# A change to a kernel

A Trainium2 kernel in raw Bass for eight cores. Each change is traced through the code before it is run; then its result is given, and at the end why.

## The inputs

From the reference program:

~~~python
kernel_name = 'mk_seq_postln_d1_jaxref_1024_168f1f'
def setup_inputs(seed: int = 0):
    np.random.seed(seed)
    _w = jnp.asarray
    def _L0_attn_setup():
        import jax, jax.numpy as jnp
        import numpy as np
        EMBED_DIM = 1024
        NUM_HEADS = 16
        HEAD_DIM = EMBED_DIM // NUM_HEADS
        def _kernel_exp(x):
            return jnp.exp(x - jnp.max(x, axis=-1, keepdims=True))
        key = jax.random.key(seed)
        ks = jax.random.split(key, 9)
        s = 1.0 / np.sqrt(EMBED_DIM)
        inp = {'x': jax.random.normal(ks[0], (4, 8192, EMBED_DIM), dtype=jnp.float32)}
        for i, name in enumerate(['q', 'k', 'v', 'o']):
            inp[f'W{name}'] = jax.random.uniform(ks[1 + 2 * i], (EMBED_DIM, EMBED_DIM), jnp.float32, -s, s)
            inp[f'b{name}'] = jax.random.uniform(ks[2 + 2 * i], (EMBED_DIM,), jnp.float32, -s, s)
        return inp
    _L0_attn_in = _L0_attn_setup()
    def _L0_ffn_setup():
        import jax, jax.numpy as jnp
        import numpy as np
        EPS = 1e-05
        def _quantize(W):
            gamma = jnp.mean(jnp.abs(W))
            return jnp.clip(jnp.round(W / (gamma + EPS)), -1.0, 1.0)
        key = jax.random.key(seed)
        k_x, k_w1, k_b1, k_w2, k_b2 = jax.random.split(key, 5)
        n_embd = 1024
        d_ff = 4 * n_embd
        B, S = (4, 4096)
        bound1 = 1.0 / np.sqrt(n_embd)
        bound2 = 1.0 / np.sqrt(d_ff)
        x = jax.random.normal(k_x, (B, S, n_embd), dtype=jnp.float32)
        W1 = jax.random.uniform(k_w1, (d_ff, n_embd), jnp.float32, -bound1, bound1)
        b1 = jax.random.uniform(k_b1, (d_ff,), jnp.float32, -bound1, bound1)
        W2 = jax.random.uniform(k_w2, (n_embd, d_ff), jnp.float32, -bound2, bound2)
        b2 = jax.random.uniform(k_b2, (n_embd,), jnp.float32, -bound2, bound2)
        return {'x': x, 'W1': W1, 'b1': b1, 'W2': W2, 'b2': b2}
    _L0_ffn_in = _L0_ffn_setup()
    _d = {
        "L0_attn_x": _L0_attn_in["x"],
        "L0_attn_Wq": _L0_attn_in["Wq"],
        "L0_attn_bq": _L0_attn_in["bq"],
        "L0_attn_Wk": _L0_attn_in["Wk"],
        "L0_attn_bk": _L0_attn_in["bk"],
        "L0_attn_Wv": _L0_attn_in["Wv"],
        "L0_attn_bv": _L0_attn_in["bv"],
        "L0_attn_Wo": _L0_attn_in["Wo"],
        "L0_attn_bo": _L0_attn_in["bo"],
        "L0_ffn_W1": _L0_ffn_in["W1"],
        "L0_ffn_b1": _L0_ffn_in["b1"],
        "L0_ffn_W2": _L0_ffn_in["W2"],
        "L0_ffn_b2": _L0_ffn_in["b2"],
    }
    _x0 = _d["L0_attn_x"]
    _d["L0_attn_x"] = jax.random.normal(jax.random.fold_in(jax.random.key(seed), 1), (16, 2048, 1024), dtype=_x0.dtype)
    del _x0
    return _d
~~~

## The kernel

This version passes the check below. Parts that the changes do not touch are left out, as marked.

~~~python
import numpy as np
import concourse.bass as bass
import concourse.mybir as mybir
from concourse.bass_utils import run_bass_kernel_spmd
from concourse.alu_op_type import AluOpType
F32 = mybir.dt.float32
BF16 = mybir.dt.bfloat16
F16 = mybir.dt.float16
F8 = mybir.dt.float8e4
AF = mybir.ActivationFunctionType
AX = mybir.AxisListType
OP = AluOpType
NCORES = 8
NSEQ = 2
S = 2048
D = 1024
# ... lines 17 to 26 left out
NS = 8
# ... lines 28 to 38 left out
AT_W = 1376
AT_WV = AT_W + 57344
AT_X = AT_WV + 57344
AT_KV = AT_X + 31744
# ... lines 43 to 82 left out
def gams(m, slot):
# ... lines 84 to 88 left out
    if m >= NS:
# ... lines 90 to 103 left out
def build_program():
# ... lines 105 to 129 left out
    def stack(at, end, specs):
        got, open_ = {}, []
        if at:
            g = nc.sbuf_tensor(f"pad{at}_{specs[0][0]}", [128, at // 4], F32)
            g.__enter__()
            open_.append(g)
        size = at
        for name, shape, dt in specs:
            g = nc.sbuf_tensor(name, shape, dt)
            got[name] = g.__enter__()
            open_.append(g)
            size += -(-int(np.prod(shape[1:])) * {F32: 4, BF16: 2, F16: 2, F8: 1}[dt] // 32) * 32
        assert size <= end, (specs[0][0], size, end)
        for g in reversed(open_):
            g.__exit__(None, None, None)
        return got
    def two(m, name):
        return [m[name + "0"], m[name + "1"]]
    m = stack(AT_COM, AT_W, [("ident", [128, 128], F32), ("b1_c", [128, F4C], F32), ("db1", [128, NJ], F32),
                              ("thr", [128, 4], F32), ("gsum2", [2, 1], F32), ("epsc", [128, 1], F32),
                              ("ksrow", [8, 128], F32), ("bmx", [1, 1], F32), ("hs", [128, 2], F32)])
    ident, b1_c, db1, thr, gsum2, epsc, ksrow, bmx, hs = (
        m[n] for n in ("ident", "b1_c", "db1", "thr", "gsum2", "epsc", "ksrow", "bmx", "hs"))
    m = stack(AT_X, AT_KV, [("xa0", [128, NP, 128], F32), ("xb0", [128, NP, 128], F32),
                            ("xa1", [128, NP, 128], F32), ("xb1", [128, NP, 128], F32)] +
              [(f"xS{i}", [128, 4, 128], F32) for i in (1, 2, 3, 4)] + [("xlo", [128, 7, 4, 128], BF16)])
    xa, xb, xlo = two(m, "xa"), two(m, "xb"), m["xlo"]
    xS1, xS2, xS3, xS4 = (m[f"xS{i}"] for i in (1, 2, 3, 4))
    m = stack(AT_KV, AT_RA, [("kv0", [128, 8 * 129], F32), ("kv1", [128, 8 * 129], F32)])
    kvacc = two(m, "kv")
    def x_hi(w, i):
        if i in (0, 4):
            return cut(xa[w % 2], "p c (t two) -> p c t two")[:, i:i + 4, :, 1]
        if i == 5:
            return cut(xb[w % 2], "p c (t two) -> p c t two")[:, 4:8, :, 1]
        return cut({1: xS2, 2: xS3, 3: xS1, 6: xS4}[i], "p c (t two) -> p c t two")[:, :, :, 1]
    wkT_ = stack(AT_W, AT_WV, [("wkT_", [128, 7, 2, 4, 512], BF16)])["wkT_"]
    wvT_ = stack(AT_WV, AT_X, [("wvT_", [128, 7, 2, 4, 512], BF16)])["wvT_"]
    wbuf = {}
    for at, n in ((AT_WV + 8192, "q22"), (AT_WV + 24576, "q11"), (AT_WV + 40960, "q21")):
        m = stack(at, AT_X, [(f"wk{n}{p}", [128, 2, 512], F32) for p in (0, 1)])
        for p in (0, 1):
            wbuf["k", p, n] = m[f"wk{n}{p}"]
    m = stack(AT_RA, SB_END, [("kk0", [128, D], F32), ("kk1", [128, D], F32),
                              ("vp0", [128, 8 * 129], F32), ("vp1", [128, 8 * 129], F32),
                              ("bk_r", [128, D], F32), ("u2k", [128, 512], F32), ("u3k", [128, 512], F32),
                              ("u2v", [128, 512], F32), ("u3v", [128, 512], F32),
                              ("nmk0", [128, H], F32), ("nmk1", [128, H], F32), ("absps", [128, 80], F32),
                              ("wsl0", [128, D], F32), ("wsl1", [128, D], F32), ("scr0", [128, D], F8),
                              ("qout0", [128, 8, 512], F8), ("wring", [128, 4, 2, 512], BF16),
                              ("wt1", [128, 512], F32), ("wt2", [128, 512], F32)])
    kk, vp, nmk, wsl = two(m, "kk"), two(m, "vp"), two(m, "nmk"), two(m, "wsl")
    bk_r, u2k, u3k, u2v, u3v, absps = (m[n] for n in ("bk_r", "u2k", "u3k", "u2v", "u3v", "absps"))
    scr0, wring, wt1, wt2 = (m[n] for n in ("scr0", "wring", "wt1", "wt2"))
    qout = [m["qout0"]]
    at_wsl = AT_RA + 8192 + 8256 + 4096 + 8192 + 128 + 320
    m = stack(AT_RA + 8192 + 8256 + 4096, at_wsl, [("wkq120", [128, 2, 512], F32), ("wkq121", [128, 2, 512], F32)])
    wbuf["k", 0, "q12"], wbuf["k", 1, "q12"] = m["wkq120"], m["wkq121"]
    m = stack(at_wsl, SB_END, [(f"wv{n}0", [128, 2, 512], F32) for n in W_RAW] +
              [("wvq111", [128, 2, 512], F32), ("wvq121", [128, 2, 512], F32), ("xk", [128, 4, 128], BF16)])
    for n in W_RAW:
        wbuf["v", 0, n] = m[f"wv{n}0"]
    wbuf["v", 1, "q11"], wbuf["v", 1, "q12"], xk = m["wvq111"], m["wvq121"], m["xk"]
    wbuf["v", 1, "q21"] = stack(AT_KV, AT_RA, [("wvq211", [128, 2, 512], F32)])["wvq211"]
    wbuf["v", 1, "q22"] = stack(AT_KV + 4128, AT_RA, [("wvq221", [128, 2, 512], F32)])["wvq221"]
    wagain = {"q12": wbuf["v", 0, "q11"], "q22": wbuf["v", 0, "q22"], "q21": wbuf["v", 0, "q21"]}
    for w in "kv":
        for p in (0, 1):
            for t, n in (("t1", "q11"), ("t3", "q12"), ("t2", "q22"), ("n4", "q21")):
                wbuf[w, p, t] = wagain[n] if w == "v" and p and n != "q11" else wbuf[w, p, n]
    gsl = [stack(AT_KV + 4128, AT_RA, [("gsl0", [128, D], F32)])["gsl0"],
           stack(at_wsl + 8192 + 1024, SB_END, [("gsl1", [128, D], F32)])["gsl1"],
           stack(at_wsl + 20480, SB_END, [("gsl2", [128, D], F32)])["gsl2"]]
    m = stack(at_wsl + 8192 + 1024 + 4096, SB_END, [("bv_r", [128, D], F32), ("qout1", [128, 8, 512], F8)])
    bv_r = m["bv_r"]
    qout.append(m["qout1"])
    wqT_ = stack(AT_W, AT_WV, [("wqT_", [128, 7, 2, 4, 512], BF16)])["wqT_"]
    m = stack(AT_WV, AT_X, [("wo0", [128, 2, D], BF16), ("wo1", [128, 2, D], BF16),
                            ("qb0", [128, D], F32), ("qb1", [128, D], F32),
# ... lines 209 to 214 stand in the diff
                              ("qTl0", [128, NP, 128], BF16), ("qTl1", [128, NP, 128], BF16),
                              ("bo_r", [128, D], F32), ("xt0", [128, D], F32), ("xt1", [128, D], F32),
                              ("x10", [128, D], F32), ("x11", [128, D], F32),
                              ("x1T0", [128, NP, 128], F32), ("x1T1", [128, NP, 128], F32),
                              ("kvTh", [128, NP, 128], BF16), ("kvTl", [128, NP, 128], BF16),
                              ("junk", [128, D], BF16), ("nma0", [128, H], F32), ("nma1", [128, H], F32),
                              ("den0", [128, H], F32), ("den1", [128, H], F32), ("lnt", [128, 16], F32)])
    bq_r, ksrep, bo_r, u2q, u3q = (m[n] for n in ("bq_r", "ksrep", "bo_r", "u2q", "u3q"))
    qTh, qTl, xt, x1, x1T, nm, den = (two(m, n) for n in ("qTh", "qTl", "xt", "x1", "x1T", "nma", "den"))
    kvTh, kvTl, junk, lnt = (m[n] for n in ("kvTh", "kvTl", "junk", "lnt"))
    m = stack(AT_RA + 32768, SB_END, [(f"wox{i}", [128, 2, D], BF16) for i in range(4)])
    wox = [m[f"wox{i}"] for i in range(4)]
    m = stack(AT_KV, AT_RA, [("wok0", [128, 2, D], BF16), ("wok1", [128, 2, D], BF16)])
    wok = two(m, "wok")
    def wo_at(si, pr):
        if si == 0:
            return wox[pr - 2] if 2 <= pr < 6 else wo[pr % 2]
        return (wo[0], wo[1], wok[0], wok[1])[pr % 4]
    m = stack(AT_W, AT_B1, [("xq0", [128, 4, 256], F32), ("xq1", [128, 4, 256], F32),
                             ("xq2", [128, 4, 256], F32), ("xq3", [128, 4, 256], F32),
                             ("tT1", [128, 4, 256], F32), ("tT2", [128, 4, 256], F32),
                             ("tT3", [128, 4, 256], F32), ("tN4", [128, 4, 256], F32),
                             ("boph0", [128, 7, 4, 256], BF16), ("bopl0", [128, 7, 4, 256], F16),
                             ("s1p0", [128, 256], F32), ("s1p1", [128, 256], F32),
                             ("u2p0", [128, 256], F32), ("u2p1", [128, 256], F32)])
    xq = [m[f"xq{i}"] for i in range(4)]
    tT1, tT2, tT3, tN4 = m["tT1"], m["tT2"], m["tT3"], m["tN4"]
    boph, bopl, s1p, u2p = [m["boph0"]], [m["bopl0"]], two(m, "s1p"), two(m, "u2p")
    m = stack(AT_B1, AT_RB, [("w1s", [128, NJ, 7, 4, 128], F8),
                               ("u3p0", [128, 256], F32), ("u3p1", [128, 256], F32)])
    w1s, u3p = m["w1s"], two(m, "u3p")
    m = stack(AT_RB, SB_END, [(f"st{q}{b}", [128, 2, 4, 128], F32) for q in (11, 12, 21, 22) for b in (0, 1)] +
              [("boph1", [128, 7, 4, 256], BF16), ("bopl1", [128, 7, 4, 256], F16),
               ("vsl0", [128, D], F32), ("vsl1", [128, D], F32),
               ("vout0", [128, 8, 512], F8), ("vout1", [128, 8, 512], F8), ("vscr", [128, D], F8)])
    st11, st12, st21, st22 = (two(m, f"st{q}") for q in (11, 12, 21, 22))
    boph.append(m["boph1"])
    bopl.append(m["bopl1"])
    vsl, vout, vscr = two(m, "vsl"), two(m, "vout"), m["vscr"]
    at_bop1 = AT_RB + 32768
    at_vsl = at_bop1 + 28672
    m = stack(AT_W, AT_W + 61440, [("fA11", [128, NJ, 128], F32), ("fA21", [128, NJ, 128], F32),
                                     ("fA220", [128, NJ, 128], F32), ("fS1", [128, NJ, 128], F32),
                                     ("fS2", [128, NJ, 128], F32), ("fS3", [128, NJ, 128], F32),
                                     ("lA11", [128, NJ, 128], F16), ("lS2", [128, NJ, 128], F16),
                                     ("lS1", [128, NJ, 128], F16)])
    fA11, fA21, fA22, fS1, fS2, fS3 = m["fA11"], m["fA21"], [m["fA220"]], m["fS1"], m["fS2"], m["fS3"]
    lA11, lS2, lS1 = m["lA11"], m["lS2"], m["lS1"]
    m = stack(AT_B1, AT_B1 + 57344, [("w2b", [128, 5, NJ, 512], F8), ("fA12", [128, NJ, 128], F32),
                                     ("fS4", [128, NJ, 128], F32)])
    w2b, fA12, fS4 = m["w2b"], m["fA12"], m["fS4"]
    m = stack(AT_B1 + 57344, AT_RB, [("junk2", [128, D], BF16), ("lS3", [128, NJ, 128], F16),
                                       ("lnt2", [128, 16], F32)])
    junk2, lS3, lnt2 = m["junk2"], m["lS3"], m["lnt2"]
    m = stack(AT_RB, at_bop1, [("ra0", [128, D], F32), ("ra1", [128, D], F32),
                                 ("rb0", [128, D], F32), ("rb1", [128, D], F32),
                                 ("fA221", [128, NJ, 128], F32),
                                 ("lA12", [128, NJ, 128], F16), ("lS4", [128, NJ, 128], F16)])
    ra, rb, lA12, lS4 = two(m, "ra"), two(m, "rb"), m["lA12"], m["lS4"]
    fA22.append(m["fA221"])
    m = stack(at_bop1, at_vsl, [("lA22", [128, NJ, 128], F16), ("s1u0", [128, 512], F32), ("s1u1", [128, 512], F32),
# ... lines 276 to 279 left out
    w2a = stack(at_vsl, SB_END, [("w2a", [128, 2, NJ, 512], F8)])["w2a"]
# ... lines 281 to 301 left out
    d_wo6, d_gsl = mk("d_wo6"), mks("d_gsl", 2)
# ... lines 303 to 311 left out
    t_kvt, t_m, t_qtr, t_o, t_x1 = mk("t_kvt"), mk("t_m"), mk("t_qtr"), mk("t_o"), mk("t_x1")
# ... lines 313 to 323 left out
    v_kvt, v_ml, v_qd, v_qn, v_qTl = (mk(f"v_{n}") for n in ("kvt", "ml", "qd", "qn", "qTl"))
# ... lines 325 to 375 left out
    def sync_program(e):
        def load_x(w):
            si, i = divmod(w % NM, NS)
# ... lines 379 to 401 left out
        def load_wo(si, prs):
            for pr in prs:
                if si == 0 and pr >= 6:
                    e.wait_ge(t_m, 2 * (pr - 5))
                elif si == 1 and pr < 2:
                    e.wait_ge(t_m, 2 * (pr + 7))
                elif si == 1 and pr < 4:
                    e.wait_ge(t_kvt, 4)
                elif si == 1:
                    e.wait_ge(t_m, 16 + 2 * (pr - 3))
# ... lines 412 to 487 left out
        for m in range(NM):
            if m >= 1:
                load_x(m + 1)
            if m == NS:
# ... lines 492 to 500 left out
            if m >= NS:
                for q in range(4 * (m - NS) + 2, min(4 * (m - NS) + 6, 2 * NJ)):
# ... lines 503 to 536 left out
        for n in range(NM):
# ... lines 538 to 546 left out
            if n == NS:
                load_wo(1, range(4, NP))
            if n == NS - 1:
# ... lines 550 to 617 left out
    def tensor_program(e):
# ... lines 619 to 668 left out
        def v_product(m, i):
# ... lines 670 to 674 left out
            elif i == 3 and m > 2:
                e.wait_ge(v_ve, n_ve(m - 1, 5))
                if m == NS:
# ... lines 678 to 720 left out
        def k_sums(si):
            e.wait_ge(v_kva, 24 * (si + 1))
            e.wait_ge(v_ve, n_ve(NS * (si + 1) - 1, 5))
# ... lines 724 to 741 left out
        def merged(si, ks):
            e.wait_ge(v_kvt, 2 * si + 2)
            for k in ks:
                pr, hf = divmod(k, 2)
                n = 16 * si + k
                if si and k in (0, 2):
                    e.wait_ge(v_o, 4 * (NS - 1) + k + 2)
                elif si and k == 8:
                    e.wait_ge(s_x1T, 4 * NS)
# ... lines 751 to 764 left out
                e.matmul(bank[:, :], kvTl[:, pr, :], wo_at(si, pr)[:, 0, cols], start=False, stop=True).then_inc(t_m, 1)
        def q_transposed(n, r):
# ... lines 767 to 771 left out
            elif n == NS:
# ... lines 773 to 784 left out
        def o_proj(n, r):
            si = n // NS
# ... lines 787 to 792 left out
            for c in range(NP):
                if n % NS == 0 and c in (0, NP - 1):
# ... lines 795 to 808 left out
        def x1_transposed(n, r, banks):
# ... lines 810 to 812 left out
            for rr in range(2):
                for k in range(4):
                    c = 4 * rr + k
                    last = e.transpose(banks[rr][:, k * 128:(k + 1) * 128],
                                       x1[r][:, c * 128:(c + 1) * 128], ident[:])
# ... lines 818 to 906 left out
        for m in range(1, NM):
            for i in range(7):
# ... lines 909 to 911 left out
                if i == 3 and m == NS:
                    e.wait_ge(v_ve, n_ve(NS - 1, 5))
# ... lines 914 to 918 left out
                if i == 4 and m == NS:
# ... lines 920 to 925 left out
        for n in range(NM):
# ... lines 927 to 950 left out
            if n == NS + 1:
# ... lines 952 to 957 left out
            if n == NS:
# ... lines 959 to 970 left out
    def scalar_program(e):
# ... lines 972 to 1017 left out
        def kv_hi(si):
            if si:
                e.wait_ge(t_m, 16)
# ... lines 1021 to 1028 left out
        def m_hi(si, ks):
            if si:
                e.wait_ge(t_o, 2 * NS)
            for k in ks:
                pr, hf = divmod(k, 2)
                if k == 14 and si == 0:
                    q_hi(0, 0)
                e.wait_ge(t_m, 16 * si + k + 1)
                e.activation(mh[:, pr, hf * 512:hf * 512 + 512], mbank[k % 4][:, :], AF.Identity).then_inc(s_mh, 1)
# ... lines 1038 to 1064 left out
        def q_start(n):
            e.wait_ge(t_x, 7 * (NM + n) + 1)
            if n:
                e.wait_ge(v_qe, 6 * n)
            else:
                e.wait_ge(t_kv, NM)
            e.activation(u2q[:], p0[:, :], AF.Identity).then_inc(s_qs1, 1)
# ... lines 1072 to 1074 left out
        def q_hi(n, r):
            for rr in range(2):
                e.wait_ge(t_qtr, 4 * n + 2 * r + rr + 1)
                if n:
                    e.wait_ge(t_o, 2 * (n - 1) + r + 1)
                e.activation(qTh[r][:, 4 * rr:4 * rr + 4, :].rearrange("p a b -> p (a b)"),
                             q_banks(n, r)[rr][:, :], AF.Identity).then_inc(s_qTh, 1)
# ... lines 1082 to 1094 left out
        def ln1_sum(n, b):
            k = 2 * n + b
            e.wait_ge(v_o, 2 * k + 2)
            e.activation(junk[:], x1[b][:], AF.Identity, accum_out=lnt[:, b:b + 1]).then_inc(s_ln1, 1)
        def ln1_rest(n, b):
            k = 2 * n + b
            e.wait_ge(v_ln1, 2 * k + 2)
            e.activation(junk[:], x1[b][:], AF.Square, scale=D ** -0.5, bias=lnt[:, 4 + b:5 + b],
# ... lines 1103 to 1111 left out
            e.activation(x1[b][:], x1[b][:], AF.Identity, bias=lnt[:, 12 + b:13 + b],
# ... lines 1113 to 1163 left out
                         accum_out=lnt2[:, 6:7]).then_inc(s_ln2, 1)
            e.wait_ge(v_ln2, 4 * u + 3)
            e.activation(lnt2[:, 8:10], lnt2[:, 6:8], AF.Ln).then_inc(s_ln2, 1)
            e.wait_ge(s_ln2, 8 * u + 5)
            e.activation(lnt2[:, 10:12], lnt2[:, 8:10], AF.Exp, scale=-0.5).then_inc(s_ln2, 1)
            e.wait_ge(v_ln2, 4 * u + 4)
            e.activation(rb[b][:], rb[b][:], AF.Identity, bias=lnt2[:, 13:14], scale=lnt2[:, 11:12]).then_inc(s_ln2, 1)
            e.activation(ra[b][:], ra[b][:], AF.Identity, bias=lnt2[:, 12:13], scale=lnt2[:, 10:11]).then_inc(s_ln2, 1)
        for w in "kv":
            for n in W_RAW:
                w_hi(w, 0, n)
                w_hi(w, 1, n)
        k_exp(0, 0)
        k_exp(0, 1)
        v_block(0, 0)
        v_block(0, 1)
        w_hi("k", 0, "t2")
        w_hi("k", 1, "t2")
        v_block(0, 2)
        w_hi("k", 0, "t3")
        w_hi("k", 1, "t3")
        v_block(0, 3)
        w_hi("k", 0, "t1")
        w_hi("k", 1, "t1")
        k_start(1)
        side(0, 7)
        w_hi("k", 0, "n4")
        w_hi("k", 1, "n4")
        for slot in range(4):
            side(1, slot)
        k_exp(1, 0)
        k_exp(1, 1)
        for slot in range(4, 7):
            side(1, slot)
        w_hi("v", 0, "t1")
        w_hi("v", 0, "t2")
        v_block(1, 0)
        w_hi("v", 0, "n4")
        w_hi("v", 0, "t3")
        v_block(1, 1)
        v_block(1, 2)
        v_block(1, 3)
        side(1, 7)
        for m in range(2, NM):
            side(m, 0)
            k_start(m)
            side(m, 1)
            if m == 2:
                w_hi("v", 1, "t2")
                w_hi("v", 1, "t3")
                w_hi("v", 1, "t1")
                w_hi("v", 1, "n4")
            side(m, 2)
            side(m, 3)
            k_exp(m, 0)
            v_start(m)
            k_exp(m, 1)
            side(m, 4)
            side(m, 5)
            side(m, 6)
# ... lines 1224 to 1241 stand in the diff
                x1_turned(n - 2, 0)
                x1_turned(n - 2, 1)
# ... lines 1244 to 1249 stand in the diff
                if n == NM - 1:
                    x_operand_hi(0, 0)
                ln1_rest(n - 1, 0)
            if n == 2:
                kv_hi(1)
        q_hi(NM - 1, 0)
        q_hi(NM - 1, 1)
        x_operand_hi(0, 1)
        ln1_sum(NM - 2, 1)
        ln1_rest(NM - 2, 1)
        for i in range(2, 7):
            x_operand_hi(0, i)
        x1_turned(NM - 2, 0)
        ln1_sum(NM - 1, 0)
        ln1_rest(NM - 1, 0)
        x1_turned(NM - 2, 1)
        for P in range(NPAIR):
            g, j = divmod(P, NJ)
            if P in (2, 4):
                x1_turned(NM - 1, P // 2 - 1)
            f1_start(P)
            if P == 0:
                ln1_sum(NM - 1, 1)
            elif P == 1:
                ln1_rest(NM - 1, 1)
            late = 3 if g == 0 else 0
            if g + 1 < NG and j - late in (2, 4, 6, 7, 8, 9, 10):
                x_operand_hi(g + 1, (2, 4, 6, 7, 8, 9, 10).index(j - late))
            f1_rest(P)
        for u in range(NU):
            b = u % 2
            if u:
                ln2_sums(u - 1)
            e.wait_ge(t_u, 7 * u + 1)
            if u >= 2:
                e.wait_ge(v_u, 9 * (u - 2) + 1)
            e.activation(s1u[b][:], PB[4 * b][:, :], AF.Identity).then_inc(s_us1, 1)
            if u:
                ln2_rest(u - 1)
        s, v, c = 8 * (NU - 1), 4 * (NU - 1), 9 * (NU - 1)
        e.wait_ge(v_u, c + 7)
        e.activation(junk2[:], rb[1][:], AF.Identity, accum_out=lnt2[:, 1:2]).then_inc(s_ln2, 1)
        e.wait_ge(v_ln2, v + 2)
        e.activation(junk2[:], rb[1][:], AF.Square, scale=LN2_SQ, bias=lnt2[:, 5:6],
                     accum_out=lnt2[:, 7:8]).then_inc(s_ln2, 1)
        e.wait_ge(v_ln2, v + 3)
        e.activation(lnt2[:, 9:10], lnt2[:, 7:8], AF.Ln).then_inc(s_ln2, 1)
        e.wait_ge(s_ln2, s + 3)
        e.activation(lnt2[:, 11:12], lnt2[:, 9:10], AF.Exp, scale=-0.5).then_inc(s_ln2, 1)
        e.wait_ge(v_ln2, v + 4)
        e.activation(rb[1][:], rb[1][:], AF.Identity, bias=lnt2[:, 13:14], scale=lnt2[:, 11:12]).then_inc(s_ln2, 1)
        e.wait_ge(v_u, c + 8)
        e.activation(junk2[:, 0:512], ra[1][:, 0:512], AF.Identity, accum_out=lnt2[:, 0:1]).then_inc(s_ln2, 1)
        e.wait_ge(v_ln2, v + 6)
        e.activation(junk2[:, 0:512], ra[1][:, 0:512], AF.Square, scale=LN2_SQ, bias=lnt2[:, 4:5],
                     accum_out=lnt2[:, 6:7]).then_inc(s_ln2, 1)
        e.wait_ge(v_u, c + 9)
        e.activation(junk2[:, 512:1024], ra[1][:, 512:1024], AF.Identity, accum_out=lnt2[:, 1:2]).then_inc(s_ln2, 1)
        e.wait_ge(s_ln2, s + 8)
# ... lines 1309 to 1319 left out
    def vector_program(e):
# ... lines 1321 to 1502 left out
        def side(m, slot):
# ... lines 1504 to 1522 left out
            q = 4 * (m - NS)
            if m == NS + 1:
                kv_bias(0, slot)
            if m == NS and slot >= 4:
                q1_lt(q + slot - 4)
                q1_tern(q + slot - 4)
            elif m > NS and slot % 2 == 0:
                q1_lt(q + slot // 2)
            elif m > NS:
# ... lines 1532 to 1596 left out
        def kv_add(m):
            kva = kvacc[m // NS]
            e.wait_ge(t_kv, m + 1)
            for k, (bank, n) in enumerate(((p4, 387), (p5, 387), (p6, 258))):
                dst = kva[:, 387 * k:387 * k + n]
                if m % NS == 0:
# ... lines 1603 to 1615 left out
        def ks_row(si):
            e.wait_ge(t_kst, si + 1)
            if si:
                e.wait_ge(d_kso, 16 * si)
            e.tensor_copy(ksrow[:, :], p7[0:8, 0:128]).then_inc(v_ksr, 1)
        def kv_lo(si):
            banks = (p2, p3) if si else (p6, p7)
            for rr in range(2):
                e.wait_ge(s_kvt, 2 * si + rr + 1)
                e.scalar_tensor_tensor(kvTl[:, 4 * rr:4 * rr + 4, :].rearrange("p a b -> p (a b)"),
                                       banks[rr][:, :], 1.0,
                                       kvTh[:, 4 * rr:4 * rr + 4, :].rearrange("p a b -> p (a b)"),
                                       op0=OP.mult, op1=OP.subtract).then_inc(v_kvt, 1)
        def m_lo(si, ks):
            for k in ks:
                pr, hf = divmod(k, 2)
                cols = slice(hf * 512, hf * 512 + 512)
                if k == 14 and si == 0:
                    q_lo(0, 0)
                e.wait_ge(s_mh, 16 * si + k + 1)
                e.scalar_tensor_tensor(ml[:, pr, cols], mbank[k % 4][:, :], 1.0, mh[:, pr, cols],
                                       op0=OP.mult, op1=OP.subtract).then_inc(v_ml, 1)
        def q_u2(n):
            e.wait_ge(t_x, 7 * (NM + n) + 2)
            e.wait_ge(s_qs1, n + 1)
            add(u2q[:], p1[:, :], u2q[:]).then_inc(v_qe, 1)
        def q_u3(n):
            e.wait_ge(t_x, 7 * (NM + n) + 3)
            e.wait_ge(v_qe, 6 * n + 1)
            add(u3q[:], p2[:, :], u2q[:]).then_inc(v_qe, 1)
        def q_c22(n):
            e.wait_ge(t_x, 7 * (NM + n) + 4)
            e.wait_ge(v_qe, 6 * n + 2)
            add(qb[0][:, 512:1024], p3[:, :], u3q[:]).then_inc(v_qe, 1)
        def q_c11(n):
            e.wait_ge(t_x, 7 * (NM + n) + 5)
            if n == 0:
                e.wait_ge(d_bkvq, 48)
            add(qb[1][:, 0:512], p0[:, :], bq_r[:, 0:512]).then_inc(v_qe, 1)
        def q_c21(n):
            e.wait_ge(t_x, 7 * (NM + n) + 6)
            add(qb[0][:, 0:512], p1[:, :], u3q[:]).then_inc(v_qe, 1)
        def q_c12(n):
            e.wait_ge(t_x, 7 * (NM + n) + 7)
            add(qb[1][:, 512:1024], p3[:, :], u2q[:]).then_inc(v_qe, 1)
        def q_bias(n, r):
            e.wait_ge(v_qe, 6 * n + (6 if r else 5))
            cols = slice(512 * r, 1024)
            e.tensor_tensor(qb[r][:, cols], qb[r][:, cols], bq_r[:, cols], op=OP.add).then_inc(v_qm, 1)
        def q_max(n, r):
            k = 2 * n + r
            e.wait_ge(v_qm, 3 * k + 1)
            e.tensor_reduce(one(nm[r]), heads(qb[r]), axis=AX.X, op=OP.max, negate=True).then_inc(v_qm, 1)
            e.wait_ge(v_qm, 3 * k + 2)
            if n:
                e.wait_ge(t_qtr, 4 * (n - 1) + 2 * r + 2)
            e.tensor_tensor(heads(qs[r]), heads(qb[r]), one(nm[r]).broadcast_to([128, H, HD]),
                            op=OP.add).then_inc(v_qm, 1)
        def q_norm(n, r):
            k = 2 * n + r
# ... lines 1676 to 1682 stand in the diff
            e.wait_ge(v_qd, 4 * k + 2)
            e.tensor_scalar(den[r][:], den[r][:], EPS_DEN, None, op0=OP.add).then_inc(v_qd, 1)
            e.wait_ge(v_qd, 4 * k + 3)
            e.reciprocal(den[r][:], den[r][:]).then_inc(v_qd, 1)
            e.wait_ge(v_qd, 4 * k + 4)
            e.tensor_tensor(heads(qs[r]), heads(qs[r]), one(den[r]).broadcast_to([128, H, HD]),
                            op=OP.mult).then_inc(v_qn, 1)
        def q_lo(n, r):
            for rr in range(2):
                e.wait_ge(s_qTh, 4 * n + 2 * r + rr + 1)
                e.scalar_tensor_tensor(qTl[r][:, 4 * rr:4 * rr + 4, :].rearrange("p a b -> p (a b)"),
                                       q_banks(n, r)[rr][:, :], 1.0,
                                       qTh[r][:, 4 * rr:4 * rr + 4, :].rearrange("p a b -> p (a b)"),
                                       op0=OP.mult, op1=OP.subtract).then_inc(v_qTl, 1)
        def o_out(n, r):
            e.wait_ge(t_o, 2 * n + r + 1)
            e.wait_ge(g_xt, 2 * n + r + 1)
            if n:
                e.wait_ge(t_x1, 4 * (n - 1) + 2 * r + 2)
                e.wait_ge(d_x1b[r], 16 * n)
            for hf in range(2):
                cols = slice(512 * hf, 512 * hf + 512)
                add(x1[r][:, cols], PB[4 + 2 * r + hf][:, :], xt[r][:, cols]).then_inc(v_o, 1)
        def ln1_mean(n, r):
            k = 2 * n + r
            e.wait_ge(s_ln1, 6 * k + 1)
            e.tensor_scalar(lnt[:, 2 + r:3 + r], lnt[:, r:r + 1], -1.0 / D, None, op0=OP.mult).then_inc(v_ln1, 1)
            e.tensor_scalar(lnt[:, 4 + r:5 + r], lnt[:, r:r + 1], -(D ** -1.5), None, op0=OP.mult).then_inc(v_ln1, 1)
        def x_operand(g, k):
            if k in (0, 1, 3, 6):
                if k == 0:
                    e.wait_ge(d_xq[0], 16 * (g + 1))
                    e.wait_ge(d_xq[1], 16 * (g + 1))
                    e.tensor_tensor(tT1[:], xq[1][:], xq[0][:], op=OP.subtract).then_inc(v_xt, 1)
                elif k == 1:
                    e.wait_ge(d_xq[3], 16 * (g + 1))
                    e.wait_ge(v_xt, 4 * g + 1)
                    e.tensor_tensor(tT2[:], xq[3][:], tT1[:], op=OP.subtract).then_inc(v_xt, 1)
                elif k == 3:
                    e.tensor_tensor(tT3[:], xq[3][:], xq[1][:], op=OP.subtract).then_inc(v_xt, 1)
                else:
                    e.wait_ge(d_xq[2], 16 * (g + 1))
                    e.wait_ge(v_xt, 4 * g + 2)
                    e.tensor_tensor(tN4[:], xq[2][:], tT2[:], op=OP.subtract).then_inc(v_xt, 1)
            else:
                i = (2, 4, 5, 7, 8, 9, 10).index(k)
                src = (xq[0], tT2, tT3, tT1, xq[2], tN4, xq[3])[i]
                e.wait_ge(s_xo, 7 * g + i + 1)
                if g == 1 and i == 4:
                    for b in range(2):
                        e.wait_ge(d_x1b[b], 16 * NT)
                        e.wait_ge(d_x1t[b], 16 * NT)
                e.tensor_tensor(bopl[g % 2][:, i, :, :], src[:], boph[g % 2][:, i, :, :],
                                op=OP.subtract).then_inc(v_xo, 1)
        def f1_out(P):
            b = P % 2
            bt, jj = divmod(P, 4)
            k1, k64, k7, k5 = PB[4 * b:4 * b + 4]
            def st(a):
                return a[bt % 2][:, :, jj, :]
# ... lines 1743 to 1970 left out
        for m in range(2, NM):
# ... lines 1972 to 1983 left out
            if m == NS:
# ... lines 1985 to 1993 left out
            kv_add(m - 1)
            if m == NS:
                gamma_ends()
            k_c11(m)
            side(m, 3)
            k_c21(m)
            k_bias(m, 0)
            k_max(m, 0)
            k_c12(m)
            k_bias(m, 1)
            k_max(m, 1)
            if m == NS:
                ks_row(0)
            x_lo(m + 1, 0)
            if m == NS:
                thresholds()
                hidden_scale()
            side(m, 4)
            v_u2(m)
            x_sum(m + 1, 3)
            side(m, 5)
            v_u3(m)
            x_lo(m + 1, 2)
            x_sum(m + 1, 1)
            v_c22(m)
            x_sum(m + 1, 2)
            x_lo(m + 1, 1)
            x_lo(m + 1, 3)
            side(m, 6)
            x_lo(m + 1, 4)
            v_c21(m)
            side(m, 7)
        v_c12(NM - 1)
        x_late(NM)
        w = NM + 1
        q_u2(0)
        q_u3(0)
        kv_add(NM - 1)
        for pr in range(8):
            kv_bias(1, pr)
        q_c22(0)
        ks_row(1)
        q_c11(0)
        x_lo(w, 0)
        x_sum(w, 3)
        x_lo(w, 2)
        x_sum(w, 1)
        x_sum(w, 2)
        x_lo(w, 1)
        x_lo(w, 3)
        q_c21(0)
        q_bias(0, 0)
        q_max(0, 0)
        q_c12(0)
        x_lo(w, 4)
        x_lo(w, 5)
        x_sum(w, 4)
        x_lo(w, 6)
        q_bias(0, 1)
        q_max(0, 1)
# ... lines 2054 to 2063 stand in the diff
        q_norm(0, 1)
        q_bias(1, 0)
        q_max(1, 0)
        q_lo(0, 1)
        q_bias(1, 1)
        q_max(1, 1)
        x_lo(w, 0)
        x_sum(w, 3)
        x_lo(w, 2)
        x_sum(w, 1)
        x_sum(w, 2)
        x_lo(w, 1)
# ... lines 2076 to 2084 stand in the diff
        for n in range(2, NM):
            w = NM + n + 1
# ... lines 2087 to 2093 stand in the diff
                x_lo(w, 0)
            ln1_mean(n - 2, 1)
            q_u2(n)
            q_u3(n)
            if more:
                x_sum(w, 3)
                x_lo(w, 2)
            q_lo(n - 1, 0)
            q_c22(n)
            q_lo(n - 1, 1)
            q_c11(n)
            if more:
                x_sum(w, 1)
                x_sum(w, 2)
                x_lo(w, 1)
                x_lo(w, 3)
            q_c21(n)
            q_bias(n, 0)
            q_max(n, 0)
            q_c12(n)
            if n == NS + 1:
                m_lo(1, range(8, 16))
            q_bias(n, 1)
            q_max(n, 1)
            if more:
                x_lo(w, 4)
                x_lo(w, 5)
            q_norm(n, 0)
            if more:
                x_sum(w, 4)
                x_lo(w, 6)
            q_norm(n, 1)
            o_out(n - 1, 0)
            if n == NM - 1:
                x_operand(0, 0)
            ln1_mean(n - 1, 0)
        x_operand(0, 1)
        x_operand(0, 2)
        q_lo(NM - 1, 0)
        o_out(NM - 2, 1)
        q_lo(NM - 1, 1)
        ln1_mean(NM - 2, 1)
        for k in range(3, 11):
            x_operand(0, k)
        o_out(NM - 1, 0)
        ln1_mean(NM - 1, 0)
        o_out(NM - 1, 1)
        for P in range(NPAIR):
            g, j = divmod(P, NJ)
            f1_out(P)
            if P == 0:
                ln1_mean(NM - 1, 1)
            late = 3 if g == 0 else 0
            if g + 1 < NG and 2 <= j - late <= 12:
                x_operand(g + 1, j - late - 2)
            for k in w2steps[P]:
                quant_w2(k)
            if g == NG - 1:
                if j == 4:
                    h_a11(0)
# ... lines 2154 to 2168 left out
            if u:
                c12_out(u - 1)
            h_a12(u)
            if u:
                ln2_mean(u - 1)
            h_s4(u)
            h_s4_lo(u)
            u2_out(u)
            if u:
                ln2_var(u - 1)
            if nxt:
                h_a11(u + 1)
            u3_out(u)
            if u:
                ln2_shift(u - 1)
            if nxt:
                h_s3(u + 1)
                h_s3_lo(u + 1)
            c22_out(u)
            if nxt:
                h_s1(u + 1)
                h_s2(u + 1)
                h_s2_lo(u + 1)
            c21_out(u)
            if nxt:
                h_s1_lo(u + 1)
                h_a22(u + 1)
            else:
                last_rb()
            c11_out(u)
        last_ra()
    def gpsimd_program(e):
        def zero_blocks(si):
            kva = kvacc[si]
            e.wait_ge(v_kvb, 8 * (si + 1))
            e.wait_ge(g_qc, 4 * NJ if si else 24)
            for pr in range(8):
                col = pr * 129
                n = 16 * si + 2 * pr
                if n:
                    e.wait_ge(g_kvz, n)
                e.memset(kva[0:64, col + 64:col + 128], 0.0).then_inc(g_kvz, 1)
                e.wait_ge(g_kvz, n + 1)
                e.memset(kva[64:128, col:col + 64], 0.0).then_inc(g_kvz, 1)
            e.wait_ge(g_kvz, 16 * (si + 1))
        def store_ksum(si):
            e.wait_ge(v_ksr, si + 1)
            e.dma_start(out=ksum_hbm[si, :].rearrange("(a b) -> a b", a=8), in_=ksrow[:, :]).then_inc(d_kso, 16)
        def w1_sums(j):
            qo = qout[j % 2]
            e.wait_ge(v_qt, 2 * j + 2)
            e.tensor_tensor(qo[:, W1_S1, :], qo[:, W1_A21, :], qo[:, W1_A22, :], op=OP.add, saturate=False).then_inc(g_qc, 1)
            e.tensor_tensor(qo[:, W1_S3, :], qo[:, W1_A11, :], qo[:, W1_A21, :], op=OP.subtract, saturate=False).then_inc(g_qc, 1)
            e.wait_ge(g_qc, 4 * j + 1)
            e.tensor_tensor(qo[:, W1_S2, :], qo[:, W1_S1, :], qo[:, W1_A11, :], op=OP.subtract, saturate=False).then_inc(g_qc, 1)
            e.wait_ge(g_qc, 4 * j + 3)
            e.tensor_tensor(qo[:, W1_S4, :], qo[:, W1_A12, :], qo[:, W1_S2, :], op=OP.subtract, saturate=False).then_inc(g_qc, 1)
            e.wait_ge(g_qc, 4 * j + 4)
            e.dma_start(out=w1t[j, :, :, :], in_=qo[:, 1:8, :]).then_inc(d_w1t[j % 2], 16)
        def xt_bias(n, r):
# ... lines 2229 to 2234 stand in the diff
            e.dma_start(out=x1bd[token_tile(n, r), :, :], in_=x1[r][:]).then_inc(d_x1b[r], 16)
        def store_x1T(n, r):
            t = token_tile(n, r)
            e.wait_ge(s_x1T, 4 * n + 2 * r + 2)
            e.dma_start(out=x1td[t // 4, :, :, 128 * (t % 4):128 * (t % 4) + 128], in_=x1T[r][:]).then_inc(d_x1t[r], 16)
        def add_b2(u):
            b = u % 2
            if u == 0:
                e.wait_ge(d_b1o2, 48)
            e.wait_ge(d_rb[b], 16 * (u // 2 + 1))
            e.tensor_tensor(rb[b][:], rb[b][:], b2_r[:], op=OP.add).then_inc(g_res, 1)
            e.wait_ge(d_ra[b], 16 * (u // 2 + 1))
            e.tensor_tensor(ra[b][:], ra[b][:], b2_r[:], op=OP.add).then_inc(g_res, 1)
        def store_h(bt):
            g, jb = divmod(bt, 4)
            for q, st, done, n, sem in ((0, st11, s_h11, 4 * bt + 4, d_h11), (3, st22, s_h22, 4 * bt + 4, d_h22),
                                        (1, st21, s_h21, 4 * bt + 4, d_h21), (2, st12, v_f, 20 * bt + 20, d_h12)):
                e.wait_ge(done, n)
                e.dma_start(out=hd[g, q, :, :, 4 * jb:4 * jb + 4, :].rearrange("s p j t -> p s j t"),
                            in_=st[bt % 2][:]).then_inc(sem[bt % 2], 16)
        e.memset(ident[:], 0.0).then_inc(g_con, 1)
        e.wait_ge(g_con, 1)
        e.affine_select(out=ident[:], in_=ident[:], compare_op=OP.not_equal, fill=1.0, base=0,
                        pattern=[[-1, 128]], channel_multiplier=1).then_inc(g_con, 1)
        for k in range(2):
            e.wait_ge(g_con, 2 + k)
            e.memset(vp[k][:].rearrange("p (a b) -> p a b", b=129)[:, :, 128:129], 1.0).then_inc(g_con, 1)
        e.wait_ge(g_con, 4)
        e.memset(epsc[:], EPS_LN).then_inc(g_con, 1)
        for n in range(28):
            c, i = divmod(n, 7)
            e.wait_ge(v_qwl, n + 1)
            e.dma_start(out=wqd[i, :, :, c, :], in_=wring[:, n % 4, :, :]).then_inc(d_wqs[n % 4], 16)
        for k in range(NP):
            b = k % 2
            e.wait_ge(v_wol, k + 1)
            e.dma_start(out=wod[k, :, :, :],
                        in_=wring[:, 2 * b:2 * b + 2, :, :].rearrange("p h a b -> p h (a b)")).then_inc(d_wos[b], 16)
        e.wait_ge(v_gfin, 3)
        e.dma_start(out=gam_hbm[0:2, :], in_=gsum2[:, :]).then_inc(d_gam, 16)
        e.wait_ge(v_bmx, 2)
        e.dma_start(out=gam_hbm[2:3, :], in_=bmx[:, :]).then_inc(d_gam, 16)
        store_ksum(0)
        for j in range(6):
            w1_sums(j)
        zero_blocks(0)
        for j in range(6, NJ):
            w1_sums(j)
        zero_blocks(1)
        store_ksum(1)
        xt_bias(0, 0)
        xt_bias(0, 1)
        for n in range(NM):
            more = n + 1 < NM
            if more:
                xt_bias(n + 1, 0)
            store_x1(n, 0)
            if more:
                xt_bias(n + 1, 1)
            store_x1(n, 1)
# ... lines 2295 to 2389 left out
~~~

## The check

Each version is built for the chip and then run in the instruction-level simulator with its race detector on. The run must end, and the outputs must be finite and agree with the reference within bounds. A version can fail by a data race, a semaphore race, a deadlock, NaN or inf, wrong values, a read of memory that it has not written, or a refusal by the build. The simulator fills memory that was never written with NaN and refuses most reads of bytes that still belong to an earlier tile.

## Change 1, to the kernel above

~~~diff
--- before.py
+++ after.py
@@ -209,6 +209,7 @@
                             ("qs0", [128, D], F32), ("qs1", [128, D], F32),
                             ("mh", [128, NP, D], BF16), ("ml", [128, NP, D], BF16)])
     wo, qb, qs, mh, ml = two(m, "wo"), two(m, "qb"), two(m, "qs"), m["mh"], m["ml"]
+    qprod = stack(AT_WV + 8192 * 3 + 16384 + 12288, AT_X, [("qprod", [128, D], F32)])["qprod"]
     m = stack(AT_RA, SB_END, [("bq_r", [128, D], F32), ("ksrep", [128, D], F32),
                               ("u2q", [128, 512], F32), ("u3q", [128, 512], F32),
                               ("qTh0", [128, NP, 128], BF16), ("qTh1", [128, NP, 128], BF16),
@@ -1224,18 +1225,22 @@
             v_c11(m)
             side(m, 7)
         for n in range(NM):
+            if n == NS + 1:
+                m_hi(1, range(8))
             if n >= 2:
                 ln1_sum(n - 2, 1)
-            if n == NS + 1:
-                m_hi(1, range(8))
-            q_start(n)
+            if n != 1:
+                q_start(n)
+            if n == 2:
+                q_hi(1, 0)
+                q_hi(1, 1)
             if n >= 2:
                 ln1_rest(n - 2, 1)
             if n == 1:
                 kv_hi(0)
                 m_hi(0, range(16))
                 q_hi(0, 1)
-            elif n:
+            elif n > 2:
                 q_hi(n - 1, 0)
                 q_hi(n - 1, 1)
             if n >= 2:
@@ -1244,6 +1249,8 @@
             if n == NS + 1:
                 m_hi(1, range(8, 16))
             q_exp(n, 0)
+            if n == 0:
+                q_start(1)
             q_exp(n, 1)
             if n:
                 ln1_sum(n - 1, 0)
@@ -1676,7 +1683,7 @@
             e.wait_ge(s_qexp, k + 1)
             if n % NS == 0:
                 e.wait_ge(d_ksr, 16 * (n // NS + 1))
-            prod = x1[1] if k == 1 else qb[r]
+            prod = qb[r] if n else (qprod, x1[1])[r]
             e.tensor_tensor(prod[:], qs[r][:], ksrep[:], op=OP.mult).then_inc(v_qd, 1)
             e.wait_ge(v_qd, 4 * k + 1)
             e.tensor_reduce(one(den[r]), heads(prod), axis=AX.X, op=OP.add).then_inc(v_qd, 1)
@@ -2054,10 +2061,10 @@
         w += 1
         q_u2(1)
         q_u3(1)
+        q_c22(1)
+        kv_lo(0)
         q_norm(0, 0)
-        q_c22(1)
         q_c11(1)
-        kv_lo(0)
         q_c21(1)
         q_c12(1)
         m_lo(0, range(16))
@@ -2076,9 +2083,10 @@
         x_lo(w, 3)
         q_norm(1, 0)
         o_out(0, 0)
-        ln1_mean(0, 0)
         x_lo(w, 4)
         x_lo(w, 5)
+        o_out(0, 1)
+        ln1_mean(0, 0)
         q_norm(1, 1)
         x_sum(w, 4)
         x_lo(w, 6)
@@ -2087,7 +2095,8 @@
             more = n + 1 < NM
             if n == 3:
                 kv_lo(1)
-            o_out(n - 2, 1)
+            if n > 2:
+                o_out(n - 2, 1)
             if n == NS + 1:
                 m_lo(1, range(8))
             if more:
@@ -2229,6 +2238,7 @@
             e.wait_ge(d_xt[r], 16 * (n + 1))
             if n == 0:
                 e.wait_ge(d_b1o2, 32)
+                e.wait_ge(t_m, 1)
             e.tensor_tensor(xt[r][:], xt[r][:], bo_r[:], op=OP.add).then_inc(g_xt, 1)
         def store_x1(n, r):
             e.wait_ge(s_ln1, 6 * (2 * n + r + 1))
~~~

### Trace

1. Hunks in order.
 - Layout: new `qprod` [128, D] F32 at AT_WV + 8192*3 + 16384 + 12288.
 - Scalar loop: `m_hi(1, range(8))` goes ahead of `ln1_sum(7, 1)`; `q_start(1)` moves between `q_exp(0,0)` and `q_exp(0,1)`; `q_hi(1,*)` goes ahead of `ln1_rest(0,1)`.
 - `q_norm`: the product buffer for n=0, r=0 becomes `qprod`; n=0, r=1 keeps `x1[1]`; n>0 keeps `qb[r]`.
 - Vector prologue: `q_c22(1)` and `kv_lo(0)` go ahead of `q_norm(0,0)`.
 - Vector: `o_out(0,1)` goes ahead of `ln1_mean(0,0)` and `q_norm(1,1)`; the loop skips it at n=2.
 - Gpsimd: `xt_bias(0,*)` also waits `t_m` >= 1.

2. Bytes of `qprod`. From AT_WV: wo0, wo1 end at 8192; qb at 16384; qs at 24576; mh (8*1024*2) at 40960; ml at 57344. `qprod` starts at 53248 and ends at 57344, exactly AT_X, so the stack assert holds. It lies on `ml[:, 6:8, :]` and on the second half of `wvT_` index 6 (49152..57344).

3. Is the last V product still reading `wvT_` when `qprod` is written? `kv_add(NM - 1)` runs first on the Vector queue with `e.wait_ge(t_kv, m + 1)` = 16. The kv matmul consumes the V result, and `v_c12(NM - 1)` has already evacuated the last V product. The Trainium skill's TensorE page says that matmuls complete in program order, so the reads are over.

4. Does `m_lo(0, ...)` overwrite `qprod` too early? It writes ml pr 6, 7 at k=12..15, later on the same engine. `q_norm(0,0)` has waited `v_qd` 4*0+2 = 2 after the reduce of `prod`, so both accesses have ended. Tensor reads of ml follow `v_ml`, and k=12 is issued after the reduce. The product is written before the reduce reads it, behind `v_qd` 1. No NaN source.

5. `q_c22(1)` writes `qb[0][:, 512:1024]` before `q_norm(0,0)`. Who still needs qb[0] of n=0? The old product target was qb[0]; it is now `qprod`, and the normalisation reads only qs[0], den and ksrep. The last reader is the subtract in `q_max(0,0)`, the third `v_qm`. `q_max(0,1)` waited `v_qm` 3*1+1 = 4, so it is complete. `q_c22(1)` itself waits `v_qe` 8, given by `q_u2(1)` and `q_u3(1)`.

6. `q_c11(1)` writes `qb[1]` after the subtract of `q_max(0,1)` (`v_qm` 6). Formerly `q_u2(1)`'s wait on `s_qs1` 2 carried `q_exp(0,1)` with it; now `q_start(1)` precedes that exp. Is the order lost? `kv_lo(0)` now stands before `q_c11(1)` and waits `s_kvt` 1 and 2, which `kv_hi(0)` gives after `q_exp(0,1)` on Scalar. The exp needs the qs that this subtract wrote, so the chain is restored. In u2q, `q_start(1)` waits `v_qe` 6, which is `q_c12(0)`, the last reader.

7. Can `kv_lo(0)` and `q_c22(1)` block ahead of `q_norm(0,0)`? They would if Tensor issued `q_transposed(0,0)`, which needs `v_qn`, before the kv transposes or before product 4 of n=1. The Tensor loop body is left out. Printed evidence: `merged` for si=1 waits `v_o` 30 at k=0 and 32 at k=2, and `o_out` reads `PB[4 + 2r + hf]`, so mbank appears to be banks 4..7. `q_hi(0,0)` and `q_lo(0,0)` sit at k=14, after banks 4, 5 are drained for k=12, 13. That places `q_transposed(0,0)` late among the merged matmuls, which already wait `v_kvt` 2. Scalar needs nothing from `q_norm(0,0)` before `kv_hi(0)`: `q_start(1)` needs `v_qe` 6 and product 1, `q_exp(0,1)` needs the subtract. No cycle appears.

8. Does a reader of `v_kvt` 2 lose protection, as it no longer implies `q_c11(1)` has read p0? Merged writes banks 4..7 by step 7. `q_c21(1)` and `q_c12(1)` followed `kv_lo(0)` before as well, reading p1 and p3. p6 and p7 are still read by `kv_lo` before its increments.

9. `x1[1]` for k=1: wox starts at AT_RA + 32768, the bytes of x10; wox1 is x11 and holds wo pr 3. `q_norm(0,1)` stays behind `m_lo(0, range(16))`, so merged k=6, 7 have been read out. Unchanged.

10. `o_out(0,1)` waits `t_o` 2 and `g_xt` 2. Tensor's `o_proj(0,1)` needs `q_hi(0,1)`, `q_lo(0,1)` and mh, ml: all issued earlier. Could Tensor put n=2 products needing later Vector work ahead of it? The old Scalar code ran `ln1_sum(0,1)` (`v_o` 4) before `q_start(2)`, which frees p0; the fifth product reuses p0, so it must follow `o_proj(0,1)`. The first four use `x_lo(w,0..3)`, already issued. `q_transposed(1,1)` needs `q_norm(1,1)`, now later; if it targets banks 6, 7 it must follow `o_out(0,1)` anyway, but `q_banks` is left out. The write into x1[1] follows the reduce of `q_norm(0,1)` through `v_qd`. The count of `v_o` stays 2, then 4, and the n=2 skip avoids a duplicate.

11. Scalar at n=1: `ln1_rest(0,0)` waits `v_ln1` 2 from `ln1_mean(0,0)`, now behind `o_out(0,1)`; `q_exp(1,1)`, needed by `q_norm(1,1)`, precedes it on Scalar. No loop.

12. Scalar at n=2: `ln1_sum(0,1)` gives `s_ln1` 7, `ln1_mean(0,1)` waits 7, then `q_u2(2)` follows `q_start(2)`. `q_hi(1,r)` waits `t_qtr` 5..8 and `t_o` r+1. It would hang only if Tensor issued `x1_transposed(0,1)` before `q_transposed(1,*)`, since that needs `ln1_rest(0,1)`. Both `x1_turned(0,*)` calls follow the q_hi pair, and Vector's `q_lo(1,*)` sits amid the n=2 products, which suggests the q transposes come first. The Tensor lines are left out, so this is the residual risk.

13. `m_hi(1, range(8))` at n=9 waits `t_o` 16 and `t_m` 17..24. Merged k=0, 2 need `v_o` 30 and 32 from `o_out(7,*)`, and Vector's `m_lo(1, range(8))` already precedes `ln1_mean(7,1)`. Nothing needs `ln1_sum(7,1)` first.

14. Gpsimd `t_m` >= 1: merged k=0 needs `v_kvt` 2 and wo pairs 0 to 5. `zero_blocks` and `store_ksum(1)` come before the wait on Gpsimd, and `g_xt` is consumed in the printed code only by `o_out`. `t_m` only grows. This closes.

15. Weighing: the riskiest new access is `qprod` over the tails of `wvT_` and `ml`, closed by `e.wait_ge(t_kv, m + 1)` and by `e.wait_ge(v_qd, 4 * k + 2)`. Residual doubt lies in the unprinted Tensor order around `q_transposed(1,*)` and `x1_transposed(0,1)`, where a fault would be a deadlock. The forecast is that the version passes.

Verdict before the run: it passes the check (chance of passing: 83 in 100).

### Result

The version passed the check. It also gave the right result on a Trainium2 chip.

## Why change 1 passed

A near version failed with a data race:

~~~text
RaceCondition: Single-core race (core 0)
WRITE(x10) without proper synchronization with prior op WRITE(wox0) that updates d_wo6 to 48, but this WRITE only waited on d_wo6 >= 0. The prior op is SDMA packets on HWDGE queue of SP (qSPDynamicHW) engines 0,1,2,3,4,5,6,7,8,9,10,11,12,13,14,15 (#186 on engine 0).
Prior Instruction I-385 :  SP DMACopy out=[dt.bfloat16@wox0_set:[[2048, 128], [1, 2048]]] in=[dt.bfloat16@wod_set+524288:[[2048, 128], [1, 2048]]] queue=qSPDynamicHW mode=Copy oob_is_err=True cce_op=AluOpType.bypass single_packet=False ant_dge_precooked=True  update:S[d_wo6]+=16
[cut]
~~~

From that version to this one:

~~~diff
--- before.py
+++ after.py
@@ -210,4 +210,5 @@
                             ("mh", [128, NP, D], BF16), ("ml", [128, NP, D], BF16)])
     wo, qb, qs, mh, ml = two(m, "wo"), two(m, "qb"), two(m, "qs"), m["mh"], m["ml"]
+    qprod = stack(AT_WV + 8192 * 3 + 16384 + 12288, AT_X, [("qprod", [128, D], F32)])["qprod"]
     m = stack(AT_RA, SB_END, [("bq_r", [128, D], F32), ("ksrep", [128, D], F32),
                               ("u2q", [128, 512], F32), ("u3q", [128, 512], F32),
@@ -1683,5 +1684,5 @@
             if n % NS == 0:
                 e.wait_ge(d_ksr, 16 * (n // NS + 1))
-            prod = qb[r] if n else x1[r]
+            prod = qb[r] if n else (qprod, x1[1])[r]
             e.tensor_tensor(prod[:], qs[r][:], ksrep[:], op=OP.mult).then_inc(v_qd, 1)
             e.wait_ge(v_qd, 4 * k + 1)
~~~

The fragile place is `q_norm(0, 0)`, because `q_c22(1)` now runs ahead of it and fills `qb[0][:, 512:1024]` for n=1. The old product target `qb[0]` would overwrite that. The line that keeps it right is `prod = qb[r] if n else (qprod, x1[1])[r]`.

`qprod` occupies AT_WV+53248 to +57344, the tail of `wvT_` and `ml[:, 6:8, :]`. The `wvT_` reads are over once `kv_add(NM - 1)` has passed `e.wait_ge(t_kv, m + 1)` with value 16. The `ml` writes at k=12 to 15 come later on Vector, and `e.wait_ge(v_qd, 4 * k + 2)` has closed the reduce by then.

The near version chose `x1[r]`. `x10` starts at AT_RA+32768, exactly where `wox0` starts, and `wox0` holds wo pair 2. `q_norm(0, 0)` stands before `m_lo(0, range(16))`, so Vector had waited on nothing that implies the load. The message names that pair: WRITE(x10) against WRITE(wox0), `d_wo6` to 48.

`x1[1]` stays safe because `q_norm(0, 1)` follows `m_lo`, whose `s_mh` waits imply `t_m` 7 and 8 and so the end of the reads of `wox1`. The deciding rule, that a compute write onto bytes that an SP DMA load also writes needs a completed semaphore chain behind that load, comes from the code's layout and the message.

The trace in hindsight. The forecast was right. Steps 2 to 5 decided it: the byte range of `qprod`, the finished `wvT_` reads, the later `ml` writes, and the release of `qb[0]`. Step 9 gives the overlay of `wox` on `x10` and `x11` that the near version hit for `x10`. Steps 7, 8, 10 and 12 rested partly on left-out Tensor lines: the banks of `mbank` and `q_banks`, and the order of `q_transposed(1,*)` against `x1_transposed(0,1)`. The pass settles the deadlock doubt of steps 7, 10 and 12 in the simulator, and the chip run completed with the right result too.

To carry over. When a step that uses borrowed scratch moves ahead of the work that guarded it, list every tensor on the scratch's bytes, pending DMA loads included, and find the wait already passed at the new position for each.
